# A change to a kernel

A Trainium2 kernel in raw Bass. Each change is traced through the code before it is run; then its result is given, and at the end why.

## The inputs

From the reference program:

~~~python
kernel_name = 'mk_conv_preact_d1_conv_nchw128_r2_c775bd'
_drawn_inputs = setup_inputs
def setup_inputs(seed: int=0):
    np.random.seed(seed)
    _w = jnp.asarray
    def _rec_inputs():
        import jax
        import jax.numpy as jnp
        _gk = jax.random.key(seed)
        x = -0.0002091 + 1 * jax.random.normal(jax.random.fold_in(_gk, 1), (32, 64, 56, 56), jnp.float32)
        return x
    x = _rec_inputs()
    def _L0_conv_setup():
        import jax, jax.numpy as jnp
        import numpy as np
        from jax import lax
        BN_EPS = 1e-05
        W_BITS = 8
        def quantize_weight(w, bits):
            qmax = 2.0 ** (bits - 1) - 1.0
            scale = jnp.max(jnp.abs(w)) / qmax
            wq = jnp.round(w / scale) * scale
            return w + lax.stop_gradient(wq - w)
        def conv3x3(x, w, b):
            y = lax.conv_general_dilated(x, w, window_strides=(1, 1), padding=((1, 1), (1, 1)), dimension_numbers=('NCHW', 'OIHW', 'NCHW'))
            return y + b[None, :, None, None]
        def batchnorm(x, gamma, beta):
            mu = jnp.mean(x, axis=(0, 2, 3), keepdims=True)
            var = jnp.var(x, axis=(0, 2, 3), keepdims=True)
            xhat = (x - mu) * lax.rsqrt(var + BN_EPS)
            return gamma[None, :, None, None] * xhat + beta[None, :, None, None]
        key = jax.random.key(seed)
        ks = jax.random.split(key, 5)
        N, C, H, W = (32, 64, 56, 56)
        x = jax.random.normal(ks[0], (N, C, H, W), dtype=jnp.float32)
        w1 = jax.random.normal(ks[1], (C, C, 3, 3), dtype=jnp.float32) * 0.05
        b1 = jax.random.normal(ks[2], (C,), dtype=jnp.float32) * 0.01
        w2 = jax.random.normal(ks[3], (C, C, 3, 3), dtype=jnp.float32) * 0.05
        b2 = jax.random.normal(ks[4], (C,), dtype=jnp.float32) * 0.01
        return {'x': x, 'w1': w1, 'b1': b1, 'gamma1': jnp.ones((C,), jnp.float32), 'beta1': jnp.zeros((C,), jnp.float32), 'w2': w2, 'b2': b2, 'gamma2': jnp.ones((C,), jnp.float32), 'beta2': jnp.zeros((C,), jnp.float32)}
    _L0_conv_all = _L0_conv_setup()
    _L0_conv_in = {k: v for k, v in _L0_conv_all.items() if k in ('w1', 'b1', 'gamma1', 'beta1', 'w2', 'b2', 'gamma2', 'beta2')}
    del _L0_conv_all
    return {'x': x, 'L0_conv_w1': _L0_conv_in['w1'], 'L0_conv_b1': _L0_conv_in['b1'], 'L0_conv_gamma1': _L0_conv_in['gamma1'], 'L0_conv_beta1': _L0_conv_in['beta1'], 'L0_conv_w2': _L0_conv_in['w2'], 'L0_conv_b2': _L0_conv_in['b2'], 'L0_conv_gamma2': _L0_conv_in['gamma2'], 'L0_conv_beta2': _L0_conv_in['beta2']}
def setup_inputs(seed=0):
    import zlib
    import numpy as np
    out = dict(_drawn_inputs(seed))
    spreads = {'L0_conv_gamma1': (1.0, 0.2),
     'L0_conv_beta1': (0.0, 0.1),
     'L0_conv_gamma2': (1.0, 0.2),
     'L0_conv_beta2': (0.0, 0.1)}
    factors = {}
    for name, (base, spread) in spreads.items():
        noise = np.random.default_rng([zlib.crc32(name.encode()), seed]).standard_normal(out[name].shape)
        drawn = base * np.exp(spread * noise) if base else spread * noise
        out[name] = jnp.asarray(drawn.astype(out[name].dtype))
    for name, factor in factors.items():
        out[name] = (out[name] * factor).astype(out[name].dtype)
    return out
~~~

## The kernel

This version passes the check below. Parts that the changes do not touch are left out, as marked.

~~~python
from contextlib import ExitStack
import concourse.bass as bass
from concourse import mybir
F32 = mybir.dt.float32
F16 = mybir.dt.float16
BF16 = mybir.dt.bfloat16
U32 = mybir.dt.uint32
ALU = mybir.AluOpType
ACT = mybir.ActivationFunctionType
AX = mybir.AxisListType
P = 128
GN_EPS = 1e-5
BN_EPS = 1e-5
QMAX = 127.0
ROUND = 12582912.0
GN_SCALE = 512.0
GN_GAIN = GN_SCALE * 2.0 ** 0.5
BN_SCALE = 64.0
def conv_block_kernel(nc, x, w1, b1, g1, be1, w2, b2, g2, be2, out):
    NIMG, C, H, W = x.shape
    assert C == 64 and H == 56 and W == 56 and NIMG == 32
    NP = NIMG // 2
    PIX = H * W
    J = H // 2
    KB = J + 1
    AREA = 2 * KB * W
    RB = 7
    CH = RB * W
    NQ = J // RB
    NT = C * 9
    RES = 13
    SPILL = NP - RES
    LEAD = 2
    NJ = 2
    NPC = 5
    BUF = (0, 1, 2, 1)
    GN_CHUNK = 8 * W
    NGN = PIX // GN_CHUNK
    PAIR2 = [*range(SPILL, NP), *range(SPILL)]
    SLOT2 = [t + SPILL if t < RES - SPILL else t - (RES - SPILL) for t in range(NP)]
    PAIR3 = [*PAIR2[SPILL:2 * SPILL], PAIR2[NP - 1], *PAIR2[2 * SPILL:NP - 1], *PAIR2[:SPILL]]
    SLOT3 = [*SLOT2[SPILL:2 * SPILL], None, *SLOT2[2 * SPILL:NP - 1], *SLOT2[SPILL:2 * SPILL]]
    FREE = SLOT2[NP - 1]
    IN_PSUM = SPILL
    CUTS = [[0, CH, 2 * CH, 4 * CH, 6 * CH, PIX], [0, 4 * CH, PIX]] + [[0, PIX]] * (NP - 2)
    PARTS = [NQ + 1 if u == IN_PSUM else len(CUTS[u]) - 1 for u in range(NP)]
    FIRST = [sum(PARTS[:u]) for u in range(NP + 1)]
    XPARTS = [PARTS[u - 4] if 4 <= u < 6 else 1 for u in range(NP)]
    XCOUNT = [16 * sum(XPARTS[u % 4:u + 1:4]) for u in range(NP)]
    ACT_MADE = [*((t, j) for t in range(3) for j in range(1, 4)), (4, None)]
    SUMMED = [(4, 0), (4, 2), (4, 3)] + [(t, q) for t in range(5, 13) for q in (1, 0, 2, 3)] + [(13, 0), (13, 2), (14, 0), (14, 2), (15, 0)]
    BN_PLAN = {4: [(0, 0)], 5: [(0, 1), (0, 2)], 6: [(0, 3), (1, 0)], 7: [(1, 1), (1, 2)], 8: [(1, 3), (2, 0)],
               9: [(2, 1), (2, 2)], 10: [(2, 3), (3, 0)], 11: [(3, 1), (3, 2)], 12: [(3, 3)],
               14: [(4, 1), (13, 1), (13, 3), (14, 1)], 15: [(14, 3), (15, 1), (15, 2), (15, 3)]}
    BN_ORDER = [[r for t in sorted(BN_PLAN) for r in BN_PLAN[t]], [(t, q) for t in range(NP) for q in range(NQ)]]
    BN_GROUPS = ((16, 23, 24), (16, 32, 48, 60, 63, 64))
    assert sorted([*SUMMED, *BN_ORDER[0]]) == BN_ORDER[1]
    SPILL_AT = (6, 8, 10)
    LOAD_BEHIND = {0: (5,), 1: (6,), 2: (7, 8), 3: (9, 10), 4: (11,), 5: (12,)}
    with ExitStack() as ctx:
        def sb(name, shape, dt):
            return ctx.enter_context(nc.sbuf_tensor(name, shape, dt))
        def psum(name, shape, dt):
            return ctx.enter_context(nc.psum_tensor(name, shape, dt))
        def sem(name):
            return ctx.enter_context(nc.semaphore(name))
        y1_spill = nc.dram_tensor("y1_spill", [SPILL, P, AREA], F32, kind="Internal").ap()
        y2_spill = nc.dram_tensor("y2_spill", [SPILL, P, PIX], F32, kind="Internal").ap()
        slots = sb("slots", [P, RES, AREA], F32)
# ... lines 70 to 72 left out
        def part(n):
            nonlocal used
            used += n
            assert used <= AREA
            return xa[:, used - n:used]
# ... lines 78 to 93 left out
        wmat = [sb(f"wmat{n}", [P, 9, C], BF16) for n in (1, 2)]
        bn_avg = sb("bn_avg", [P, P], F32)
# ... lines 96 to 110 left out
        gn_b_all = sb("gn_b_all", [P, NP], F32)
        skip_s = sb("skip_s", [P, NP], F32)
        skip_b = sb("skip_b", [P, NP], F32)
        bn_tup = sb("bn_tup", [P, 4 * 2 * NQ, 6], F32)
        bn_mv = sb("bn_mv", [P, 2], F32)
        bn_acc = [sb(f"bn_acc{n}", [P, 2], F32) for n in (1, 2)]
        bn_w = sb("bn_w", [P, 2, 12], F32)
        bn_affine = sb("bn_affine", [P, 2, 2], F32)
        bn_sd = sb("bn_sd", [P, 2], F32)
        conv_ps = psum("conv_ps", [P, 3, 2, 512], F32)
        stat_ps = psum("stat_ps", [P, 512], F32)
        wt_ps = psum("wt_ps", [P, 2 * 512], BF16)
        weights_loaded = [sem(f"weights_loaded{n}") for n in (1, 2)]
        params_loaded = sem("params_loaded")
        consts_set = sem("consts_set")
        eye_made = sem("eye_made")
        ident_made = sem("ident_made")
        averages_made = sem("averages_made")
        setup_chain = sem("setup_chain")
        params_spread = sem("params_spread")
        params_ready = sem("params_ready")
# ... lines 132 to 155 left out
        round_done = [sem(f"round_done{n}") for n in (1, 2)]
# ... lines 157 to 162 left out
        bn_sums = [sem(f"bn_sums{n}") for n in (1, 2)]
        bn_combined = [sem(f"bn_combined{n}") for n in (1, 2)]
# ... lines 165 to 167 left out
        bn_coef_ready = [sem(f"bn_coef_ready{n}") for n in (1, 2)]
        halo_done = sem("halo_done")
        y1_spilled = [sem(f"y1_spilled{n}") for n in range(SPILL)]
        y1_loaded = [sem(f"y1_loaded{n}") for n in range(SPILL)]
        y2_spilled = [sem(f"y2_spilled{n}") for n in range(SPILL)]
        y2_loaded = [sem(f"y2_loaded{n}") for n in range(SPILL)]
        skip_coef = sem("skip_coef")
        x3_loaded = [sem(f"x3_loaded{b}") for b in range(4)]
        u_ready = sem("u_ready")
        sum_ready = sem("sum_ready")
        last_affine = sem("last_affine")
        out_ready = sem("out_ready")
        first_stored = [sem(f"first_stored{n}") for n in range(SPILL + 1)]
        out_stored = sem("out_stored")
        A1, B1, A2 = bn_w[:, 0, 8:9], bn_w[:, 0, 9:10], bn_w[:, 1, 8:9]
        def pair_view(t, i):
            return t[2 * i:2 * i + 2].rearrange("n c h w -> (n c) (h w)")
        def piece(ap, ph, j):
            flat = lambda a: a.rearrange("p s r w -> p s (r w)")
            if ph == 0:
# ... lines 188 to 192 left out
            return [flat(v[:, :, first:stop])]
        def whole(ap, ph):
            return ap[:, 0:PIX] if ph == 0 else ap
        def slot_of(ph, t):
            return slots[:, (t % RES) if ph == 0 else SLOT2[t]]
        def hi_of(t):
            return split[:, t % 2, 0]
        def lo_of(t):
            return split[:, t % 2, 1]
        def round_rows(slot, ph, q):
            if ph == 0:
                v = slot.rearrange("p (s m) -> p s m", s=2)[:, :, W:]
            else:
                v = slot[:, 0:PIX].rearrange("p (s m) -> p s m", s=2)
            return v[:, :, q * CH:(q + 1) * CH]
        x3_buffers = [slots[:, FREE, 0:PIX], *(
            split[:, k].rearrange("p h a -> p (h a)").bitcast(F32)[:, 0:PIX] for k in range(2)), xa[:, 0:PIX]]
        spread_ps = stat_ps[:, 0:C]
        params_ps = stat_ps[:, C:C + 6]
        combined_ps = stat_ps[:, CH + 8:CH + 10]
        def bank_of(ph, t, q, a):
            if (ph, t, q) == (1, NP - 1, NQ - 1):
                return (stat_ps[:, :], wt_ps[:, :].bitcast(F32))[a]
            return conv_ps[:, BUF[q], a]
        def part_of(ap, u, k):
            if u != IN_PSUM:
                return ap[:, CUTS[u][k]:CUTS[u][k + 1]]
            halves = ap.rearrange("p (s m) -> p s m", s=2)
            if k < NQ - 1:
                return halves[:, :, k * CH:(k + 1) * CH]
            return halves[:, k - (NQ - 1), (NQ - 1) * CH:NQ * CH]
        def sums_of(u, k):
            if u != IN_PSUM:
                return part_of(slots[:, SLOT3[u], 0:PIX], u, k)
            if k < NQ - 1:
                return conv_ps[:, BUF[k], :, 0:CH]
            return bank_of(1, NP - 1, NQ - 1, k - (NQ - 1))[:, 0:CH]
        block = ctx.enter_context(nc.Block())
        @block.sync
        def _(sp):
            for n in range(NGN):
                cols = slice(n * GN_CHUNK, (n + 1) * GN_CHUNK)
                sp.dma_start(slots[:, 0, cols], pair_view(x, 0)[:, cols]).then_inc(x0_loaded[n], 16)
            def load_in_quarters(t):
                n = PIX // 4
                for k in range(4):
                    sp.dma_start(slots[:, t, k * n:(k + 1) * n], pair_view(x, t)[:, k * n:(k + 1) * n]).then_inc(x_loaded[t], 16)
            for t in range(1, 4):
                load_in_quarters(t)
            sp.wait_ge(round_done[0], 1)
            load_in_quarters(4)
            for t in range(NP):
# ... lines 245 to 255 left out
                if t in SPILL_AT:
                    n = SPILL_AT.index(t)
                    sp.wait_ge(bn_seen[0], BN_ORDER[0].index((n, NQ - 1)) + 1)
                    sp.dma_start(y1_spill[n], slots[:, n]).then_inc(y1_spilled[n], 16)
                if t - 1 in SPILL_AT:
                    n = SPILL_AT.index(t - 1)
                    sp.wait_ge(y1_spilled[n], 16)
                    sp.dma_start(slots[:, n, 0:PIX], pair_view(x, RES + n)).then_inc(x_loaded[RES + n], 16)
            for t in range(SPILL):
                sp.wait_ge(evacuated[1], NQ * (t + 1))
                sp.dma_start(y2_spill[t], slots[:, SLOT2[t], 0:PIX]).then_inc(y2_spilled[t], 16)
            for t in range(SPILL):
                sp.wait_ge(evacuated[1], NQ * (t + SPILL + 1))
                sp.wait_ge(bn_seen[1], NQ * (t + 1))
                sp.wait_ge(y2_spilled[t], 16)
                sp.dma_start(slots[:, SLOT2[NP - SPILL + t]], y1_spill[t]).then_inc(y1_loaded[t], 16)
            sp.wait_ge(evacuated[1], NQ * (2 * SPILL + 1))
            sp.wait_ge(lo_ready[1], NQ)
            sp.dma_start(x3_buffers[3], pair_view(x, PAIR3[3])).then_inc(x3_loaded[3], 16)
            sp.wait_ge(lo_ready[1], NQ * NP)
            sp.dma_start(x3_buffers[0], pair_view(x, PAIR3[0])).then_inc(x3_loaded[0], 16)
            sp.wait_ge(round_done[1], NQ * (NP - 1))
            sp.dma_start(x3_buffers[1], pair_view(x, PAIR3[1])).then_inc(x3_loaded[1], 16)
            sp.wait_ge(round_done[1], NQ * NP)
            sp.dma_start(x3_buffers[2], pair_view(x, PAIR3[2])).then_inc(x3_loaded[2], 16)
            for u in range(NP):
                dst = pair_view(out, PAIR3[u])
                src = x3_buffers[3] if u == IN_PSUM else slots[:, SLOT3[u], 0:PIX]
                for k in range(PARTS[u]):
                    sp.wait_ge(out_ready, FIRST[u] + k + 1)
                    sp.dma_start(part_of(dst, u, k), part_of(src, u, k)).then_inc(first_stored[u] if u <= SPILL else out_stored, 16)
                    if u < 2:
                        sp.dma_start(part_of(x3_buffers[u], u, k), part_of(pair_view(x, PAIR3[u + 4]), u, k)).then_inc(x3_loaded[u], 16)
                if 1 <= u <= SPILL:
                    n = u - 1
                    sp.wait_ge(first_stored[n], 16 * PARTS[n])
                    sp.dma_start(slots[:, SLOT3[n], 0:PIX], y2_spill[n]).then_inc(y2_loaded[n], 16)
            sp.wait_ge(out_stored, 16 * (NP - 1 - SPILL))
        @block.gpsimd
        def _(pool):
            def evacuation_scale(n):
                pool.wait_ge(qscale_ready, n + 1)
                nc.gpsimd.tensor_scalar(evac_scale[:, n:n + 1], qscale[:, n:n + 1],
                                        1.0 / (GN_SCALE, BN_SCALE)[n], None, ALU.mult).then_inc(evac_scale_ready, 1)
                pool.wait_ge(evac_scale_ready, n + 1)
            nc.gpsimd.memset(identf, 0.0).then_inc(consts_set, 1)
            pool.wait_ge(consts_set, 1)
            nc.gpsimd.memset(ones, 1.0).then_inc(consts_set, 1)
            nc.gpsimd.memset(wmat[1][:, :, :], 0.0).then_inc(consts_set, 1)
            nc.gpsimd.memset(neg_half, -0.5).then_inc(consts_set, 1)
            nc.gpsimd.memset(bn_avg[:, :], 0.0).then_inc(consts_set, 1)
            nc.gpsimd.memset(neg_round, -ROUND).then_inc(consts_set, 1)
            nc.gpsimd.memset(pos_round, ROUND).then_inc(consts_set, 1)
            pool.wait_ge(consts_set, 7)
            evacuation_scale(0)
            pool.wait_ge(eye_made, 1)
            for a in range(4):
                rows = slice(32 * a, 32 * a + 32)
                for h in range(2):
                    cols = slice(C * h + 32 * (a % 2), C * h + 32 * (a % 2) + 32)
                    nc.gpsimd.tensor_scalar(bn_avg[rows, cols], eye[rows, :], 0.5 / (NP * NQ), None,
                                            ALU.mult).then_inc(averages_made, 1)
                    pool.wait_ge(averages_made, 2 * a + h + 1)
            STEPS = 7
            for t in range(NJ, NP):
                m = t % 2
                base = STEPS * (t - NJ)
                tmp = lambda c: gn_tmp[:, m, c:c + 1]
                pool.wait_ge(gn_swapped, t + 1)
                nc.gpsimd.tensor_tensor(tmp(0), gn_mv[:, m, 0:1], gn_swap[:, m, 0:1], ALU.subtract).then_inc(gn_pool, 1)
                nc.gpsimd.tensor_tensor(gn_sum[:, m, :], gn_mv[:, m, :], gn_swap[:, m, :], ALU.add).then_inc(gn_pool, 1)
                pool.wait_ge(gn_pool, base + 1)
                nc.gpsimd.tensor_scalar(tmp(1), tmp(0), tmp(0), 0.5, ALU.mult, ALU.mult).then_inc(gn_pool, 1)
                pool.wait_ge(gn_pool, base + 3)
                nc.gpsimd.tensor_scalar(tmp(2), gn_sum[:, m, 1:2], tmp(1), 2 * GN_EPS, ALU.add, ALU.add).then_inc(gn_pool, 1)
                pool.wait_ge(gn_pool, base + 4)
                nc.gpsimd.tensor_tensor(tmp(3), tmp(2), neg_half, ALU.pow).then_inc(gn_pool, 1)
                pool.wait_ge(gn_pool, base + 5)
                nc.gpsimd.tensor_scalar(tmp(4), tmp(3), tmp(3), tmp(2), ALU.mult, ALU.mult).then_inc(gn_pool, 1)
                pool.wait_ge(gn_pool, base + 6)
                nc.gpsimd.tensor_scalar(tmp(5), tmp(4), -0.5 * GN_GAIN, 1.5 * GN_GAIN, ALU.mult, ALU.add).then_inc(gn_pool, 1)
                pool.wait_ge(gn_pool, base + 7)
                nc.gpsimd.tensor_tensor(gn_s_all[:, t:t + 1], tmp(5), tmp(3), ALU.mult).then_inc(gn_scale_ready, 1)
                pool.wait_ge(gn_scale_ready, t - NJ + 1)
                nc.gpsimd.tensor_scalar(gn_b_all[:, t:t + 1], gn_s_all[:, t:t + 1], gn_sum[:, m, 0:1], -0.5, ALU.mult,
                                        ALU.mult).then_inc(gn_coef_ready, 1)
            evacuation_scale(1)
        @block.scalar
        def _(sc):
            sc.dma_start(wraw[0], w1.rearrange("o i a b -> o (i a b)")).then_inc(weights_loaded[0], 16)
            for r, v in enumerate((b1, g1, be1, b2, g2, be2)):
                sc.dma_start(par_rows[r:r + 1].rearrange("r (h c) -> r h c", h=2),
                             v.rearrange("(r c) -> r c", r=1).unsqueeze(1).to_broadcast([1, 2, C])).then_inc(params_loaded, 16)
            sc.dma_start(wraw[1], w2.rearrange("o i a b -> o (i a b)")).then_inc(weights_loaded[1], 16)
            def affine(ph, t):
                if ph == 0:
                    return ACT.Identity, gn_b_all[:, t:t + 1], gn_s_all[:, t:t + 1]
                return ACT.Relu, B1, A1
            def wait_source(ph, t):
                if ph == 0:
                    sc.wait_ge(gn_coef_ready, t + 1)
                elif t >= NP - SPILL:
                    sc.wait_ge(y1_loaded[t - (NP - SPILL)], 16)
                else:
                    sc.wait_ge(halo_done, 32 * (PAIR2[t] + 1))
            def hi_whole(ph, t):
                func, bias, scale = affine(ph, t)
                wait_source(ph, t)
                nc.scalar.activation(whole(hi_of(t), ph), whole(slot_of(ph, t), ph), func, bias=bias,
                                     scale=scale).then_inc(hi_ready[ph], NQ)
            def hi_piece(ph, t, j):
                func, bias, scale = affine(ph, t)
                if j == 0:
                    wait_source(ph, t)
                for h, a in zip(piece(hi_of(t), ph, j), piece(slot_of(ph, t), ph, j)):
                    ins = nc.scalar.activation(h, a, func, bias=bias, scale=scale)
                ins.then_inc(hi_ready[ph], 1)
            def hi_and_act(t, j):
                hi_piece(0, t, j)
                func, bias, scale = affine(0, t)
                for a in piece(slot_of(0, t), 0, j):
                    ins = nc.scalar.activation(a, a, func, bias=bias, scale=scale)
                ins.then_inc(act_ready, 1)
            def act_whole(t):
                func, bias, scale = affine(0, t)
                a = whole(slot_of(0, t), 0)
                nc.scalar.activation(a, a, func, bias=bias, scale=scale).then_inc(act_ready, 1)
            def evacuate(ph, t, q):
                sc.wait_ge(round_done[ph], NQ * t + q + 1)
                if ph == 1 and q == 0 and t < 2:
                    if t == 0:
                        sc.wait_ge(hi_ready[1], NQ)
                        sc.wait_ge(direct_act[1], NQ)
                    else:
                        sc.wait_ge(lo_ready[1], 2 * NQ)
                dst = round_rows(slot_of(ph, t), ph, q)
                src, bias, scale = conv_ps[:, BUF[q], :, 0:CH], par[:, 3 * ph:3 * ph + 1], evac_scale[:, ph:ph + 1]
                total = None
                if ph == 0 and (t, q) in SUMMED:
                    n = SUMMED.index((t, q))
                    total = ysums[:, 0, n:n + 1]
                if (ph, t, q) == (0, NP - 1, NQ - 1):
                    nc.scalar.activation(dst[:, 1], src[:, 1], ACT.Identity, bias=bias, scale=scale).then_inc(half_taken, 1)
                    sc.wait_ge(half_seen, 1)
                    dst, src = dst[:, 0], src[:, 0]
                nc.scalar.activation(dst, src, ACT.Identity, bias=bias, scale=scale, accum_out=total).then_inc(evacuated[ph], 1)
            def sum_squares(t, q):
                if (t, q) in SUMMED:
                    n = SUMMED.index((t, q))
                    if n >= 2:
                        sc.wait_ge(squared, n - 1)
                    nc.scalar.activation(squares[n % 2], conv_ps[:, BUF[q], :, 0:CH], ACT.Square, bias=par[:, 0:1],
                                         scale=evac_scale[:, 0:1], accum_out=ysums[:, 1, n:n + 1]).then_inc(squared, 1)
            def weight_round(n):
                sc.wait_ge(inverse_ready, n + 1)
                nc.scalar.activation(wraw[n], wraw[n], ACT.Identity, bias=pos_round,
                                     scale=wstat[0:C, n + 2:n + 3]).then_inc(rounded, 1)
            def weight_quantise(n, first, stop):
                if first == 0:
                    sc.wait_ge(rounded, n + 1)
                nc.scalar.activation(wq[n][:, first:stop], wraw[n].rearrange("o (i t) -> o t i", t=9)[:, first:stop], ACT.Identity,
                                     bias=neg_round).then_inc(quantised, 1)
            def gn_sqrt(t):
                sc.wait_ge(gn_var_ready, t + 1)
                nc.scalar.activation(gn_sd[:, :], gn_tmp[:, t % 2, 2:3], ACT.Sqrt).then_inc(gn_sd_ready, 1)
# ... lines 421 to 483 left out
            def bn_sqrt(ph):
                sc.wait_ge(bn_var_ready[ph], 1)
                nc.scalar.activation(bn_sd[:, ph:ph + 1], bn_w[:, ph, 3:4], ACT.Sqrt, scale=-1.0).then_inc(bn_sd_ready[ph], 1)
            bn_sqrt(0)
            sc.wait_ge(bn_coef_ready[0], 1)
            sc.wait_ge(evac_scale_ready, 2)
            for j in range(4):
                hi_piece(1, 0, j)
# ... lines 492 to 496 left out
            evacuate(1, 0, 2)
            hi_piece(1, 1, 3)
            for t in range(1, NP):
                evacuate(1, t - 1, 3)
                if t + 1 < NP:
                    hi_whole(1, t + 1)
                    for q in range(3):
                        evacuate(1, t, q)
            bn_sqrt(1)
            sc.wait_ge(skip_coef, 3)
            for u in range(NP):
                if u >= 6:
                    if u - 4 == IN_PSUM:
                        sc.wait_ge(first_stored[IN_PSUM], 16 * PARTS[IN_PSUM])
                    else:
                        sc.wait_ge(out_ready, FIRST[u - 3])
                    sc.dma_start(x3_buffers[u % 4], pair_view(x, PAIR3[u])).then_inc(x3_loaded[u % 4], 16)
                if u >= NP - SPILL:
                    sc.wait_ge(y2_loaded[u - (NP - SPILL)], 16)
                bias, scale = skip_b[:, PAIR3[u]:PAIR3[u] + 1], A2
                if u == IN_PSUM:
                    sc.wait_ge(last_affine, 1)
                    bias, scale = bn_w[:, 1, 11:12], bn_w[:, 1, 10:11]
                for k in range(PARTS[u]):
                    y = sums_of(u, k)
                    nc.scalar.activation(y, y, ACT.Identity, bias=bias, scale=scale).then_inc(u_ready, 1)
        @block.vector
        def _(dve):
            def chain(semaphore):
                n = 0
                def step(ins):
                    nonlocal n
                    n += 1
                    ins.then_inc(semaphore, 1)
                    dve.wait_ge(semaphore, n)
                return step
# ... lines 533 to 545 left out
            def weight_absmax(n):
                dve.wait_ge(weights_loaded[n], 16)
                setup_step(nc.vector.tensor_reduce(wabs[0:C, n:n + 1], wraw[n], AX.X, ALU.max, apply_absolute_value=True))
                dve.wait_ge(consts_set, 7)
                nc.vector.tensor_scalar(wabsb, ones[0:C, :], wabs[0:C, n:n + 1], None, ALU.mult).then_inc(absmax_ready, 1)
            def weight_scale(n):
                dve.wait_ge(absmax_spread, n + 1)
                setup_step(nc.vector.tensor_reduce(wstat[:, n:n + 1], spread_ps, AX.X, ALU.max))
                nc.vector.tensor_scalar(qscale[:, n:n + 1], wstat[:, n:n + 1], 1.0 / QMAX, None, ALU.mult).then_inc(qscale_ready, 1)
                dve.wait_ge(qscale_ready, n + 1)
                nc.vector.reciprocal(wstat[:, n + 2:n + 3], qscale[:, n:n + 1]).then_inc(inverse_ready, 1)
# ... lines 557 to 568 left out
            def conv1_matrix():
                dve.wait_ge(transposed, 1)
                nc.vector.tensor_copy(wmat[0][:, :, :].rearrange("p t o -> p (t o)"), wt_ps[:, 0:NT]).then_inc(wmat_ready, 1)
            def conv2_matrix():
                dve.wait_ge(transposed, 2)
                nc.vector.tensor_scalar(wmat[1][:, :, :].rearrange("p t o -> p (t o)"), wt_ps[:, 0:NT], pow2[:, 0:1], None,
                                        ALU.mult).then_inc(wmat_ready, 1)
            def gn_stats(t, first=0, stop=NGN):
                m = t % 2
                if first == 0:
# ... lines 579 to 588 left out
            def gn_aggregate(t):
                m = t % 2
                dve.wait_ge(gn_tuples, t + 1)
                if t >= 2:
                    dve.wait_ge(gn_coef_ready, t - 1)
                nc.vector.bn_aggr(gn_mv[:, m, :], gn_tup[:, m].rearrange("p a b -> p (a b)")).then_inc(gn_aggregated, 1)
                dve.wait_ge(gn_aggregated, t + 1)
                nc.vector.stream_shuffle(gn_swap[:, m, :], gn_mv[:, m, :], [n ^ 1 for n in range(32)]).then_inc(gn_swapped, 1)
# ... lines 597 to 615 left out
            def apart(ph, t, j):
                return (t < 2 and j == 0) if ph == 0 else t == 0
            def area_of(ph, t, j):
                if apart(ph, t, j):
                    return slots[:, RES - 1] if ph == 0 else xa
                return slot_of(ph, t)
# ... lines 622 to 646 left out
            def act_and_lo(ph, t, j=None):
                act(ph, t, j)
                lo(ph, t, j)
            bn_steps = [chain(s) for s in bn_step]
            taken = [0, 0]
            def bn_stats(ph, *rounds):
                for t, q in rounds:
                    n = taken[ph]
                    assert BN_ORDER[ph][n] == (t, q)
                    g = sum(n >= stop for stop in BN_GROUPS[ph])
                    first = BN_GROUPS[ph][g - 1] if g else 0
                    if n == first and g:
                        dve.wait_ge(bn_sums[ph], g)
                    last = (ph, t, q) == (0, NP - 1, NQ - 1)
                    raw = last or (ph, t) == (1, NP - 1)
                    if raw:
                        dve.wait_ge(round_done[ph], NQ * t + q + 1)
                        dve.wait_ge(evac_scale_ready, ph + 1)
                        rows = [bank_of(ph, t, q, s)[:, 0:CH] for s in range(2)]
                    else:
                        dve.wait_ge(evacuated[ph], NQ * t + q + 1)
                        rows = [round_rows(slot_of(ph, t), ph, q)[:, s] for s in range(2)]
                    for s in range(2):
                        if last and s == 1:
                            ins.then_inc(half_seen, 1)
                            dve.wait_ge(half_taken, 1)
                        ins = nc.vector.bn_stats(bn_tup[:, 2 * (n - first) + s, :], rows[s])
                    ins.then_inc(bn_seen[ph], 1)
                    taken[ph] += 1
                    if n + 1 == BN_GROUPS[ph][g]:
                        bn_accumulate(ph, first, n + 1, raw)
# ... lines 678 to 694 left out
            def bn_add_summed():
                step = bn_steps[0]
                dve.wait_ge(evacuated[0], NQ * (NP - 1) + 1)
                dve.wait_ge(squared, len(SUMMED))
                step(nc.vector.tensor_reduce(ytotal, ysums, AX.X, ALU.add))
                step(nc.vector.scalar_tensor_tensor(out=bn_acc[0][:, :], in0=ytotal, scalar=0.5 / CH, in1=bn_acc[0][:, :],
                                                    op0=ALU.mult, op1=ALU.add))
            def bn_coefficients(ph):
                step = chain(bn_chain[ph])
                v = lambda c: bn_w[:, ph, c:c + 1]
                mean, neg_mean, neg_var, root = v(0), v(4), v(3), v(5)
                half_gamma, beta = bn_affine[:, ph, 0:1], bn_affine[:, ph, 1:2]
                dve.wait_ge(bn_combined[ph], 1)
                step(nc.vector.tensor_copy(bn_w[:, ph, 0:2], combined_ps))
                step(nc.vector.scalar_tensor_tensor(out=v(2), in0=mean, scalar=mean, in1=v(1), op0=ALU.mult, op1=ALU.subtract))
                nc.vector.tensor_scalar(neg_var, v(2), 0.0, BN_EPS, ALU.min, ALU.subtract).then_inc(bn_var_ready[ph], 1)
                step(nc.vector.tensor_scalar(neg_mean, mean, -1.0, None, ALU.mult))
                dve.wait_ge(bn_sd_ready[ph], 1)
                step(nc.vector.reciprocal(root, bn_sd[:, ph:ph + 1]))
                nc.vector.tensor_tensor(v(7), root, half_gamma, ALU.mult)
                step(nc.vector.scalar_tensor_tensor(out=v(6), in0=root, scalar=root, in1=neg_var, op0=ALU.mult, op1=ALU.mult))
                step(nc.vector.scalar_tensor_tensor(out=v(8), in0=v(6), scalar=3.0, in1=v(7), op0=ALU.add, op1=ALU.mult))
                shift = nc.vector.scalar_tensor_tensor(out=v(9), in0=v(8), scalar=neg_mean, in1=beta, op0=ALU.mult, op1=ALU.add)
                if ph == 0:
                    shift.then_inc(bn_coef_ready[0], 1)
                else:
                    nc.vector.tensor_scalar(v(10), v(8), evac_scale[:, 1:2], None, ALU.mult)
                    step(shift)
                    nc.vector.tensor_scalar(skip_b[:, :], gn_b_all[:, :], v(9), None, ALU.add).then_inc(skip_coef, 1)
                    dve.wait_ge(skip_coef, 3)
                    i = PAIR3[IN_PSUM]
                    nc.vector.tensor_scalar(v(11), v(8), par[:, 3:4], skip_b[:, i:i + 1], ALU.mult, ALU.add).then_inc(last_affine, 1)
            def skip_coefficients():
                nc.vector.tensor_scalar(skip_s[:, :], gn_s_all[:, :], 1.0 / GN_SCALE, None, ALU.mult).then_inc(skip_coef, 1)
                nc.vector.tensor_scalar(gn_b_all[:, :], gn_b_all[:, :], 1.0 / GN_SCALE, None, ALU.mult).then_inc(skip_coef, 1)
                dve.wait_ge(skip_coef, 2)
# ... lines 731 to 821 left out
            for t in range(1, NP):
                bn_stats(1, (t - 1, 3))
                if t == 1:
                    skip_coefficients()
                if t + 1 < NP:
                    act_and_lo(1, t + 1)
                bn_stats(1, (t, 0), (t, 1), (t, 2))
            bn_stats(1, (NP - 1, 3))
            bn_coefficients(1)
            for u in range(NP):
                i = PAIR3[u]
                dve.wait_ge(x3_loaded[u % 4], XCOUNT[u])
                for k in range(PARTS[u]):
                    xs, y = part_of(x3_buffers[u % 4], u, k), sums_of(u, k)
                    dst = xs if u == IN_PSUM else y
                    dve.wait_ge(u_ready, FIRST[u] + k + 1)
                    nc.vector.scalar_tensor_tensor(out=y, in0=xs, scalar=skip_s[:, i:i + 1], in1=y, op0=ALU.mult,
                                                   op1=ALU.add).then_inc(sum_ready, 1)
                    dve.wait_ge(sum_ready, FIRST[u] + k + 1)
                    nc.vector.scalar_tensor_tensor(out=dst, in0=y, scalar=0.0, in1=xs, op0=ALU.max, op1=ALU.add).then_inc(out_ready, 1)
        @block.tensor
        def _(pe):
            def keep_warm(n, count):
                for _ in range(count):
                    nc.tensor.matmul(conv_ps[:, 0, 0, 0:CH], wmat[n][:, 0:2, :].rearrange("p t o -> p (t o)"),
                                     wmat[n][:, :, :].rearrange("p t o -> p (t o)")[:, 0:CH], start=True, stop=True)
            def spread_absmax(n):
                pe.wait_ge(absmax_ready, n + 1)
                nc.tensor.transpose(spread_ps, wabsb, identf).then_inc(absmax_spread, 1)
            def weight_transposes(n):
                for tap in range(9):
                    if tap in (0, 5):
                        pe.wait_ge(quantised, 2 * n + (1 if tap == 0 else 2))
                    for h in range(2):
                        mm = nc.tensor.transpose(wt_ps[C * h:C * h + C, tap * C:tap * C + C], wq[n][:, tap, :], identb)
                mm.then_inc(transposed, 1)
            TAPS = ((1, 1), (1, 0), (1, 2), (0, 1), (0, 0), (0, 2), (2, 1), (2, 0), (2, 2))
            def one_tile(ph, t, n, part, q, a, b, last):
# ... lines 860 to 878 left out
            hi_all, lo_all = split[:, :, 0], split[:, :, 1]
            def conv(ph, t, pieced=False, after=None):
                for q in range(NQ):
                    if q == 3 and (ph, t) == (1, NP - 1):
                        pe.wait_ge(bn_combined[0], 1)
                    elif q == 3:
                        pe.wait_ge(evacuated[ph], t * NQ + 2)
                    elif t >= 1:
                        pe.wait_ge(evacuated[ph], t * NQ + (-3, 0, -1)[q])
                    earlier = (t, 1) if q == 3 else (t - 1, (0, 3, 2)[q])
                    if ph == 0 and earlier in SUMMED:
                        pe.wait_ge(squared, SUMMED.index(earlier) + 1)
                    for part, ready in ((hi_all, hi_ready), (lo_all, lo_ready)):
                        if pieced:
                            pe.wait_ge(ready[ph], NQ * t + q + 1)
                        elif q == 0:
                            pe.wait_ge(ready[ph], t * NQ + NQ)
                        for n in range(9):
                            for a in range(2):
                                for b in range(2):
                                    mm = one_tile(ph, t, n, part, q, a, b, n == 8 and part is lo_all)
                    mm.then_inc(round_done[ph], 1)
                    if after and q in after:
                        after[q]()
            pe.wait_ge(ident_made, 1)
            pe.wait_ge(consts_set, 7)
            spread_absmax(0)
            keep_warm(1, 10)
            pe.wait_ge(qscale_ready, 1)
            pe.wait_ge(params_loaded, 6 * 16)
            nc.tensor.transpose(params_ps, par_rows[0:6], identf[0:6, 0:6]).then_inc(params_spread, 1)
            weight_transposes(0)
            keep_warm(1, 2)
            pe.wait_ge(wmat_ready, 1)
            for t in range(NPC):
                conv(0, t, True)
            for t in range(NPC, NP - 4):
                conv(0, t)
            conv(0, NP - 4, False, {2: lambda: spread_absmax(1)})
            conv(0, NP - 3)
            conv(0, NP - 2, False, {2: lambda: weight_transposes(1)})
            conv(0, NP - 1)
            def bn_combine(ph):
                pe.wait_ge(averages_made, 8)
                pe.wait_ge(bn_sums[ph], len(BN_GROUPS[ph]) - 1)
                if ph == 1:
                    pe.wait_ge(bn_seen[1], NQ * NP)
                nc.tensor.matmul(combined_ps, bn_avg[:, :], bn_acc[ph][:, :], start=True, stop=False)
                pe.wait_ge(bn_sums[ph], len(BN_GROUPS[ph]))
                nc.tensor.matmul(combined_ps, bn_avg[:, :], bn_mv[:, :], start=False, stop=True).then_inc(bn_combined[ph], 1)
            pe.wait_ge(evacuated[0], NQ * NP - 3)
            pe.wait_ge(squared, len(SUMMED))
            pe.wait_ge(wmat_ready, 2)
            keep_warm(1, 16)
            bn_combine(0)
            keep_warm(1, 18)
            pe.wait_ge(evacuated[0], NQ * NP)
            conv(1, 0, True)
            conv(1, 1, True)
            for t in range(2, NP):
                conv(1, t)
            bn_combine(1)
_INS = ['x', 'L0_conv_w1', 'L0_conv_b1', 'L0_conv_gamma1', 'L0_conv_beta1',
        'L0_conv_w2', 'L0_conv_b2', 'L0_conv_gamma2', 'L0_conv_beta2']
def kernel(**inputs):
    import numpy as _np
    import concourse.bacc as _bacc
    from concourse import mybir as _mybir
    from concourse.bass_utils import run_bass_kernel_spmd as _run
    nc = _bacc.Bacc("TRN2", target_bir_lowering=False, num_devices=1)
    arrays, args = {}, []
    for name in _INS:
        a = _np.ascontiguousarray(inputs[name])
        arrays[f"in_{name}_dram"] = a
        args.append(nc.dram_tensor(f"in_{name}_dram", a.shape, _mybir.dt.from_np(a.dtype), kind="ExternalInput").ap())
    shape = inputs["x"].shape
    args.append(nc.dram_tensor("out_0_dram", shape, _mybir.dt.float32, kind="ExternalOutput").ap())
    conv_block_kernel(nc, *args)
    r = _run(nc, [arrays], core_ids=[0])
    return r.results[0]["out_0_dram"]
~~~

## The check

Each version is built for the chip and then run in the instruction-level simulator with its race detector on. The run must end, and the outputs must be finite and agree with the reference within bounds. A version can fail by a data race, a semaphore race, a deadlock, NaN or inf, wrong values, a read of memory that it has not written, or a refusal by the build. The simulator fills memory that was never written with NaN and refuses most reads of bytes that still belong to an earlier tile. The race detector takes semaphore waits and drains, with what follows from them, as order. Queue order serves between TensorE's matmuls and transposes, except in the row-tile case below; on another engine it does not order a compute instruction's write after an earlier compute instruction's read, whatever the distance. It also counts as data races, when nothing orders them, two engines on one PSUM bank and 32-partition quadrant, reads included; two matmuls from different row tiles of one tiling mode into one bank and quadrant; and two Pool instructions in which different Q7 cores both read or both write the same 16 partitions, the cores being counted from each operand's start partition. A wait on an engine's compute instruction covers its earlier compute instructions. Most reads of SBUF or PSUM bytes last written under another tensor's name are refused, padding included.

## Change 1, to the kernel above

~~~diff
--- before.py
+++ after.py
@@ -38,14 +38,16 @@
     NGN = PIX // GN_CHUNK
     PAIR2 = [*range(SPILL, NP), *range(SPILL)]
     SLOT2 = [t + SPILL if t < RES - SPILL else t - (RES - SPILL) for t in range(NP)]
-    PAIR3 = [*PAIR2[SPILL:2 * SPILL], PAIR2[NP - 1], *PAIR2[2 * SPILL:NP - 1], *PAIR2[:SPILL]]
-    SLOT3 = [*SLOT2[SPILL:2 * SPILL], None, *SLOT2[2 * SPILL:NP - 1], *SLOT2[SPILL:2 * SPILL]]
+    IN_PSUM = 1
+    RELOAD_INTO = (0, 2, 3)
+    PAIR3 = [PAIR2[SPILL], PAIR2[NP - 1], *PAIR2[SPILL + 1:NP - 1], *PAIR2[:SPILL]]
+    SLOT3 = [SLOT2[SPILL], None, *SLOT2[SPILL + 1:NP - 1], *SLOT2[SPILL:2 * SPILL]]
     FREE = SLOT2[NP - 1]
-    IN_PSUM = SPILL
-    CUTS = [[0, CH, 2 * CH, 4 * CH, 6 * CH, PIX], [0, 4 * CH, PIX]] + [[0, PIX]] * (NP - 2)
-    PARTS = [NQ + 1 if u == IN_PSUM else len(CUTS[u]) - 1 for u in range(NP)]
+    CUTS0 = [0, CH, 2 * CH, 4 * CH, 6 * CH, PIX]
+    PARTS = [len(CUTS0) - 1] + [NQ] * (NP - 1)
     FIRST = [sum(PARTS[:u]) for u in range(NP + 1)]
-    XPARTS = [PARTS[u - 4] if 4 <= u < 6 else 1 for u in range(NP)]
+    STORE_OF = [1, 1, 2, 2] + [NQ] * (NP - 6) + [2, 1]
+    XPARTS = [PARTS[0] if u == 4 else 1 for u in range(NP)]
     XCOUNT = [16 * sum(XPARTS[u % 4:u + 1:4]) for u in range(NP)]
     ACT_MADE = [*((t, j) for t in range(3) for j in range(1, 4)), (4, None)]
     SUMMED = [(4, 0), (4, 2), (4, 3)] + [(t, q) for t in range(5, 13) for q in (1, 0, 2, 3)] + [(13, 0), (13, 2), (14, 0), (14, 2), (15, 0)]
@@ -117,9 +119,9 @@
         bn_w = sb("bn_w", [P, 2, 12], F32)
         bn_affine = sb("bn_affine", [P, 2, 2], F32)
         bn_sd = sb("bn_sd", [P, 2], F32)
-        conv_ps = psum("conv_ps", [P, 3, 2, 512], F32)
-        stat_ps = psum("stat_ps", [P, 512], F32)
-        wt_ps = psum("wt_ps", [P, 2 * 512], BF16)
+        conv_ps = psum("conv_ps", [P, NQ, 2, 512], F32)
+        stat_ps = conv_ps[:, NQ - 1, 0]
+        wt_ps = conv_ps[:, NQ - 1, 1].bitcast(BF16)
         weights_loaded = [sem(f"weights_loaded{n}") for n in (1, 2)]
         params_loaded = sem("params_loaded")
         consts_set = sem("consts_set")
@@ -174,6 +176,10 @@
         skip_coef = sem("skip_coef")
         x3_loaded = [sem(f"x3_loaded{b}") for b in range(4)]
         u_ready = sem("u_ready")
+        diag_clear = sem("diag_clear")
+        diag_ready = sem("diag_ready")
+        seeded = sem("seeded")
+        skip_added = sem("skip_added")
         sum_ready = sem("sum_ready")
         last_affine = sem("last_affine")
         out_ready = sem("out_ready")
@@ -212,21 +218,23 @@
         combined_ps = stat_ps[:, CH + 8:CH + 10]
         def bank_of(ph, t, q, a):
             if (ph, t, q) == (1, NP - 1, NQ - 1):
-                return (stat_ps[:, :], wt_ps[:, :].bitcast(F32))[a]
+                return conv_ps[:, NQ - 1, a]
             return conv_ps[:, BUF[q], a]
-        def part_of(ap, u, k):
-            if u != IN_PSUM:
-                return ap[:, CUTS[u][k]:CUTS[u][k + 1]]
-            halves = ap.rearrange("p (s m) -> p s m", s=2)
-            if k < NQ - 1:
-                return halves[:, :, k * CH:(k + 1) * CH]
-            return halves[:, k - (NQ - 1), (NQ - 1) * CH:NQ * CH]
-        def sums_of(u, k):
-            if u != IN_PSUM:
-                return part_of(slots[:, SLOT3[u], 0:PIX], u, k)
-            if k < NQ - 1:
-                return conv_ps[:, BUF[k], :, 0:CH]
-            return bank_of(1, NP - 1, NQ - 1, k - (NQ - 1))[:, 0:CH]
+        def part_of(ap, u, first, stop):
+            if u == 0:
+                return ap[:, CUTS0[first]:CUTS0[stop]]
+            if u == IN_PSUM:
+                return ap.rearrange("p (s m) -> p s m", s=2)[:, :, first * CH:stop * CH]
+            return ap[:, 2 * first * CH:2 * stop * CH]
+        def banked(ap, u, k):
+            if u == IN_PSUM:
+                return part_of(ap, u, k, k + 1)
+            return part_of(ap, u, k, k + 1).rearrange("p (s m) -> p s m", s=2)
+        def sums_in(k):
+            return conv_ps[:, k, :, 0:CH]
+        def out_of(u):
+            return x3_buffers[u % 4] if u == IN_PSUM else slots[:, SLOT3[u], 0:PIX]
+        skip_diag = [wmat[0][:, :, :].rearrange("p t o -> p (t o)").bitcast(F32)[:, P * n:P * n + P] for n in range(2)]
         block = ctx.enter_context(nc.Block())
         @block.sync
         def _(sp):
@@ -278,19 +286,33 @@
             sp.dma_start(x3_buffers[1], pair_view(x, PAIR3[1])).then_inc(x3_loaded[1], 16)
             sp.wait_ge(round_done[1], NQ * NP)
             sp.dma_start(x3_buffers[2], pair_view(x, PAIR3[2])).then_inc(x3_loaded[2], 16)
-            for u in range(NP):
-                dst = pair_view(out, PAIR3[u])
-                src = x3_buffers[3] if u == IN_PSUM else slots[:, SLOT3[u], 0:PIX]
-                for k in range(PARTS[u]):
-                    sp.wait_ge(out_ready, FIRST[u] + k + 1)
-                    sp.dma_start(part_of(dst, u, k), part_of(src, u, k)).then_inc(first_stored[u] if u <= SPILL else out_stored, 16)
-                    if u < 2:
-                        sp.dma_start(part_of(x3_buffers[u], u, k), part_of(pair_view(x, PAIR3[u + 4]), u, k)).then_inc(x3_loaded[u], 16)
-                if 1 <= u <= SPILL:
-                    n = u - 1
-                    sp.wait_ge(first_stored[n], 16 * PARTS[n])
-                    sp.dma_start(slots[:, SLOT3[n], 0:PIX], y2_spill[n]).then_inc(y2_loaded[n], 16)
-            sp.wait_ge(out_stored, 16 * (NP - 1 - SPILL))
+            def store(u):
+                for first in range(0, PARTS[u], STORE_OF[u]):
+                    stop = first + STORE_OF[u]
+                    sp.wait_ge(out_ready, FIRST[u] + stop)
+                    sp.dma_start(part_of(pair_view(out, PAIR3[u]), u, first, stop),
+                                 part_of(out_of(u), u, first, stop)).then_inc(first_stored[u] if u <= SPILL else out_stored, 16)
+                    if u == 0:
+                        sp.dma_start(part_of(x3_buffers[0], u, first, stop),
+                                     part_of(pair_view(x, PAIR3[4]), u, first, stop)).then_inc(x3_loaded[0], 16)
+            def wait_stored(u):
+                sp.wait_ge(first_stored[u], 16 * (PARTS[u] // STORE_OF[u]))
+            def reload_sums(n):
+                wait_stored(RELOAD_INTO[n])
+                sp.dma_start(slots[:, SLOT3[RELOAD_INTO[n]], 0:PIX], y2_spill[n]).then_inc(y2_loaded[n], 16)
+            store(0)
+            store(1)
+            reload_sums(0)
+            store(2)
+            wait_stored(IN_PSUM)
+            sp.dma_start(x3_buffers[1], pair_view(x, PAIR3[5])).then_inc(x3_loaded[1], 16)
+            store(3)
+            reload_sums(1)
+            store(4)
+            reload_sums(2)
+            for u in range(5, NP):
+                store(u)
+            sp.wait_ge(out_stored, 16 * sum(PARTS[u] // STORE_OF[u] for u in range(SPILL + 1, NP)))
         @block.gpsimd
         def _(pool):
             def evacuation_scale(n):
@@ -340,6 +362,19 @@
                 nc.gpsimd.tensor_scalar(gn_b_all[:, t:t + 1], gn_s_all[:, t:t + 1], gn_sum[:, m, 0:1], -0.5, ALU.mult,
                                         ALU.mult).then_inc(gn_coef_ready, 1)
             evacuation_scale(1)
+            pool.wait_ge(round_done[0], NQ * NP)
+            for n in range(2):
+                nc.gpsimd.memset(skip_diag[n], 0.0).then_inc(diag_clear, 1)
+            pool.wait_ge(diag_clear, 2)
+            pool.wait_ge(skip_coef, 1)
+            for u in range(1, NP):
+                if u >= 3:
+                    pool.wait_ge(skip_added, NQ * (u - 2))
+                i = PAIR3[u]
+                for h in range(2):
+                    half = slice(C * h, C * h + C)
+                    nc.gpsimd.tensor_scalar(skip_diag[u % 2][half, half], bn_avg[half, half], skip_s[half, i:i + 1],
+                                            2.0 * NP * NQ, ALU.mult, ALU.mult).then_inc(diag_ready, 1)
         @block.scalar
         def _(sc):
             sc.dma_start(wraw[0], w1.rearrange("o i a b -> o (i a b)")).then_inc(weights_loaded[0], 16)
@@ -503,23 +538,32 @@
                     for q in range(3):
                         evacuate(1, t, q)
             bn_sqrt(1)
+            def first_affine(k):
+                y = part_of(out_of(0), 0, k, k + 1)
+                nc.scalar.activation(y, y, ACT.Identity, bias=skip_b[:, PAIR3[0]:PAIR3[0] + 1], scale=A2).then_inc(u_ready, 1)
+            def seed(u, k):
+                if u == IN_PSUM:
+                    src, bias, scale = sums_in(k), bn_w[:, 1, 11:12], bn_w[:, 1, 10:11]
+                else:
+                    sc.wait_ge(out_ready, FIRST[u - 1] + k + 1)
+                    src, bias, scale = banked(out_of(u), u, k), skip_b[:, PAIR3[u]:PAIR3[u] + 1], A2
+                nc.scalar.activation(sums_in(k), src, ACT.Identity, bias=bias, scale=scale).then_inc(seeded, 1)
             sc.wait_ge(skip_coef, 3)
-            for u in range(NP):
-                if u >= 6:
-                    if u - 4 == IN_PSUM:
-                        sc.wait_ge(first_stored[IN_PSUM], 16 * PARTS[IN_PSUM])
-                    else:
-                        sc.wait_ge(out_ready, FIRST[u - 3])
-                    sc.dma_start(x3_buffers[u % 4], pair_view(x, PAIR3[u])).then_inc(x3_loaded[u % 4], 16)
+            first_affine(0)
+            first_affine(1)
+            sc.wait_ge(last_affine, 1)
+            for k in range(3):
+                seed(IN_PSUM, k)
+                first_affine(k + 2)
+            seed(IN_PSUM, 3)
+            for u in range(2, NP):
                 if u >= NP - SPILL:
                     sc.wait_ge(y2_loaded[u - (NP - SPILL)], 16)
-                bias, scale = skip_b[:, PAIR3[u]:PAIR3[u] + 1], A2
-                if u == IN_PSUM:
-                    sc.wait_ge(last_affine, 1)
-                    bias, scale = bn_w[:, 1, 11:12], bn_w[:, 1, 10:11]
-                for k in range(PARTS[u]):
-                    y = sums_of(u, k)
-                    nc.scalar.activation(y, y, ACT.Identity, bias=bias, scale=scale).then_inc(u_ready, 1)
+                for k in range(NQ):
+                    if k == NQ - 1 and 6 <= u + 3 < NP:
+                        sc.wait_ge(out_ready, FIRST[u])
+                        sc.dma_start(x3_buffers[(u + 3) % 4], pair_view(x, PAIR3[u + 3])).then_inc(x3_loaded[(u + 3) % 4], 16)
+                    seed(u, k)
         @block.vector
         def _(dve):
             def chain(semaphore):
@@ -828,17 +872,21 @@
                 bn_stats(1, (t, 0), (t, 1), (t, 2))
             bn_stats(1, (NP - 1, 3))
             bn_coefficients(1)
-            for u in range(NP):
-                i = PAIR3[u]
+            dve.wait_ge(x3_loaded[0], XCOUNT[0])
+            for k in range(PARTS[0]):
+                xs, y = part_of(x3_buffers[0], 0, k, k + 1), part_of(out_of(0), 0, k, k + 1)
+                dve.wait_ge(u_ready, k + 1)
+                nc.vector.scalar_tensor_tensor(out=y, in0=xs, scalar=skip_s[:, PAIR3[0]:PAIR3[0] + 1], in1=y, op0=ALU.mult,
+                                               op1=ALU.add).then_inc(sum_ready, 1)
+                dve.wait_ge(sum_ready, k + 1)
+                nc.vector.scalar_tensor_tensor(out=y, in0=y, scalar=0.0, in1=xs, op0=ALU.max, op1=ALU.add).then_inc(out_ready, 1)
+            for u in range(1, NP):
                 dve.wait_ge(x3_loaded[u % 4], XCOUNT[u])
-                for k in range(PARTS[u]):
-                    xs, y = part_of(x3_buffers[u % 4], u, k), sums_of(u, k)
-                    dst = xs if u == IN_PSUM else y
-                    dve.wait_ge(u_ready, FIRST[u] + k + 1)
-                    nc.vector.scalar_tensor_tensor(out=y, in0=xs, scalar=skip_s[:, i:i + 1], in1=y, op0=ALU.mult,
-                                                   op1=ALU.add).then_inc(sum_ready, 1)
-                    dve.wait_ge(sum_ready, FIRST[u] + k + 1)
-                    nc.vector.scalar_tensor_tensor(out=dst, in0=y, scalar=0.0, in1=xs, op0=ALU.max, op1=ALU.add).then_inc(out_ready, 1)
+                for k in range(NQ):
+                    dve.wait_ge(skip_added, NQ * (u - 1) + k + 1)
+                    nc.vector.scalar_tensor_tensor(out=banked(out_of(u), u, k), in0=sums_in(k), scalar=0.0,
+                                                   in1=banked(x3_buffers[u % 4], u, k), op0=ALU.max,
+                                                   op1=ALU.add).then_inc(out_ready, 1)
         @block.tensor
         def _(pe):
             def keep_warm(n, count):
@@ -923,9 +971,10 @@
                 pe.wait_ge(bn_sums[ph], len(BN_GROUPS[ph]) - 1)
                 if ph == 1:
                     pe.wait_ge(bn_seen[1], NQ * NP)
-                nc.tensor.matmul(combined_ps, bn_avg[:, :], bn_acc[ph][:, :], start=True, stop=False)
+                nc.tensor.matmul(combined_ps, bn_avg[:, :], bn_acc[ph][:, :], start=ph == 0, stop=False, skip_group_check=ph == 1)
                 pe.wait_ge(bn_sums[ph], len(BN_GROUPS[ph]))
-                nc.tensor.matmul(combined_ps, bn_avg[:, :], bn_mv[:, :], start=False, stop=True).then_inc(bn_combined[ph], 1)
+                nc.tensor.matmul(combined_ps, bn_avg[:, :], bn_mv[:, :], start=False, stop=True,
+                                 skip_group_check=ph == 1).then_inc(bn_combined[ph], 1)
             pe.wait_ge(evacuated[0], NQ * NP - 3)
             pe.wait_ge(squared, len(SUMMED))
             pe.wait_ge(wmat_ready, 2)
@@ -938,6 +987,21 @@
             for t in range(2, NP):
                 conv(1, t)
             bn_combine(1)
+            pe.wait_ge(bn_sums[1], len(BN_GROUPS[1]))
+            for _ in range(40):
+                nc.tensor.matmul(conv_ps[:, NQ - 1, 1, CH + 8:512], wmat[1][:, 0:2, :].rearrange("p t o -> p (t o)"),
+                                 wmat[1][:, :, :].rearrange("p t o -> p (t o)")[:, 0:512 - CH - 8], start=False, stop=True,
+                                 skip_group_check=True)
+            for u in range(1, NP):
+                pe.wait_ge(diag_ready, 2 * u)
+                pe.wait_ge(x3_loaded[u % 4], XCOUNT[u])
+                for k in range(NQ):
+                    pe.wait_ge(seeded, NQ * (u - 1) + k + 1)
+                    xs = banked(x3_buffers[u % 4], u, k)
+                    for h in range(2):
+                        mm = nc.tensor.matmul(sums_in(k)[:, h], skip_diag[u % 2], xs[:, h], start=False, stop=True,
+                                              skip_group_check=True)
+                    mm.then_inc(skip_added, 1)
 _INS = ['x', 'L0_conv_w1', 'L0_conv_b1', 'L0_conv_gamma1', 'L0_conv_beta1',
         'L0_conv_w2', 'L0_conv_b2', 'L0_conv_gamma2', 'L0_conv_beta2']
 def kernel(**inputs):
~~~

### Trace

1. Hunks in order.
- Constants: `IN_PSUM = 1`, `RELOAD_INTO`, new `PAIR3`, `SLOT3`, `PARTS`, `STORE_OF`, `XPARTS`.
- PSUM: one `conv_ps` of 4×2 banks; `stat_ps` is bank (3,0), `wt_ps` bank (3,1).
- Semaphores `diag_clear`, `diag_ready`, `seeded`, `skip_added`.
- Helpers `part_of`, `banked`, `sums_in`, `out_of`; `skip_diag` inside `wmat[0]`.
- SP: stores and reloads.
- Pool: builds `skip_diag`.
- ACT: `first_affine`, `seed` into PSUM, x3 loads.
- DVE: one op per round for u ≥ 1.
- PE: `bn_combine(1)` without start, 40 filler matmuls, skip matmuls with `start=False`.

2. Constants. PAIR2 = [3..15,0,1,2]; SLOT2 = [3..12,0,1,2,3,4,5]. PAIR3 = [6,2,7..15,0,1,3,4,5], 16 distinct pairs. SLOT3 = [6,None,7..12,0..4,6,7,8]. `RELOAD_INTO` (0,2,3) gives slots 6,7,8, equal to SLOT3[13..15]. PARTS = [5,4,…]; FIRST = 0,5,9,13,…. XCOUNT: u=0..3 16; u=4 96; u=5,6,7 32; u=8 112. Buffer 0 gets 1+5 loads by u=4, which is 96.

3. Space. PSUM is 8 banks of 2 KiB, 16384 bytes a partition, the whole of it, and the earlier 6+1+1 banks. `wmat[0]` holds 576 bf16 = 288 fp32 a row; `skip_diag` takes columns 0:256.

4. Where do the last pair's sums lie? `BUF = (0, 1, 2, 1)` is unchanged. For t=15, q=0,1,2 go to BUF 0,1,2 and `bank_of` sends q=3 to `conv_ps[:, NQ - 1, a]`. `sums_in(k)` is buffer k, so the four rounds match, and `part_of` for `IN_PSUM` takes columns k·392 of each half, as `round_rows` does.

5. Does a seed written by ACT survive? The Trainium skill, PSUM — Partial Sum Buffer, states that ACT writes leave the written-bits alone, that a matmul without start adds where the bit is set and overwrites where it is clear, and that a start clears a whole bank on the quadrants written. So columns 0:392 of all eight banks need set bits. Each bank's last start belongs to its t=15 round, which then accumulates over nine taps; the exact columns are in `one_tile`, left out. No printed matmul after `conv(1, 15)` has a start, which keeps those bits as the round left them.

6. `bn_combine(1)` with `start=ph == 0`: does it add onto the ph 0 result in columns 400:402 of bank (3,0)? The round (1,15,3) is an accumulation into that bank and opens it with a start, clearing bits bank-wide; the round covers 392 columns, so 400:402 stay clear. The first matmul overwrites, the second adds. A start here would have cleared the bits of step 5. The 40 fillers in bank (3,1), columns 400:512, likewise overwrite first and then add finite products of `wmat[1]`; nothing reads them.

7. Bank (3,1) conflicts. DVE reads it in `bn_stats(1, (15, 3))`; `pe.wait_ge(bn_seen[1], NQ * NP)` in `bn_combine(1)` precedes the fillers. ACT touches it in `seed(IN_PSUM, 3)`. What orders that against the fillers? ACT waits `skip_coef` 3 and `last_affine` 1. Both come from DVE in `bn_coefficients(1)`, after `dve.wait_ge(bn_combined[ph], 1)`. `bn_combined[1]` is incremented by the second combine matmul, which comes before the 40 fillers in the PE queue, so it covers none of them. The fillers carry no increment. The next PE increment is `skip_added` 1. Does `seed(IN_PSUM, 3)` wait on anything after it? Its branch `if u == IN_PSUM:` has no wait, and `first_affine(k)` has none. ACT's sequence is first_affine 0, 1, wait `last_affine`, seed 0, first_affine 2, seed 1, first_affine 3, seed 2, first_affine 4, seed 3. No wait on `skip_added` or `out_ready` lies in it. In the other direction, the fillers wait only on `bn_sums[1]`. So PE writes columns 400:512 of bank (3,1) on 128 partitions (the stationary operand is 128 columns wide) while ACT reads and writes columns 0:392 of the same bank and quadrants, unordered. The check counts two engines on one bank and quadrant as a data race, and the same skill page states that disjoint columns collide too.

8. Bank (3,0): PE's combine writes and DVE's `tensor_copy(bn_w[:, ph, 0:2], combined_ps)` precede `last_affine` through `step`; seed 3 follows that wait. Banks 0–2: DVE's raw `bn_stats` reads come before `last_affine` as well.

9. Steady state of bank k. u=2, k=0: seed waits `out_ready` ≥ FIRST[1]+1 = 6, DVE's op for (1,0). PE waits `seeded` ≥ 5; DVE waits `skip_added` ≥ 5. u=8, k=2: `out_ready` ≥ 29+3 = 32, the op for (7,2), as FIRST[7] = 29. u=15, k=3: `seeded` 60, `skip_added` 60. ACT increments `seeded` 4×15 = 60 times. DVE's write to the slot follows ACT's read of it through `seeded` and `skip_added`.

10. `skip_diag`. Memsets follow `round_done[0]` 64, after the last reads of `wmat[0]` by conv1, and write under the tensor's own name. Values: `bn_avg[half, half]` is diagonal 0.5/64; times 128 gives 1, times `skip_s`. Off-diagonal blocks stay zero by `diag_clear` 2. Rewrite at u=3 waits `skip_added` ≥ 4, the end of u=1 on buffer 1. The two halves use partitions 0–63 and 64–127. Rewrites of one half are ordered through PE's `diag_ready` wait. `skip_coef` 1 is the `skip_s` write. `diag_ready` ≥ 2u can be met only after both halves of u, but u=1 and u=2 issue without a wait between, and the Trainium skill, GPSIMD Engine Reference, warns that consecutive Pool instructions are no barrier between cores. Counting cores from each start partition, halves of different u touch the same partitions with the same cores; `bn_avg` was last written behind `averages_made`. A doubt remains here, weaker than step 7.

11. x3 loads. u+3=6 is issued at u=3, k=3, waiting `out_ready` ≥ 13, the end of u=2 on buffer 2. Buffer 1 for u=5 follows `wait_stored(IN_PSUM)`, 64 for four stores. u+3=8 waits FIRST[5] = 21, the end of u=4; u+3=9 waits the end of u=5. The last, 15, waits FIRST[12], the end of u=11 on buffer 3.

12. SP progress. `store(0)` needs `out_ready` 1..5; `reload_sums(0)` 80; `store(2)` waits 11, 13; buffer 1 load precedes `store(3)`. Final count: u=4..13 one store each, u=14 two, u=15 four, 16×16 = 256. No cycle appears, since each reload is issued long before u=13.

13. Weighing. The build fits and the operands are legal; values and counts close. The filler matmuls and `seed(IN_PSUM, 3)` share bank (3,1) with no semaphore path in either direction on any schedule, which ranks above the Pool doubt of step 10. The run is expected to stop on that PSUM bank conflict, a data race.

Verdict before the run: it fails with a data race (chance of passing: 14 in 100).

### Result

The version failed with a data race.

~~~text
PsumBankConflict: PSUM bank conflict (core 0): Activation READ(conv_ps) and the earlier PE WRITE(conv_ps) both use PSUM bank 7, partitions 0-31, and nothing orders them: the earlier instruction is PE instruction #9537 and engine Activation is only synchronized with PE instructions through #9497.
Prior Instruction I-12164 :  PE Matmult out=[dt.float32@conv_ps_set+3984:[[4096, 128], [1, 112]]] in=[dt.bfloat16@wmat2_set:[[576, 128], [1, 112]], dt.bfloat16@wmat2_set:[[576, 128], [1, 128]]] start_tensor_calc=False stop_tensor_calc=True tile_size=(128, 128) tile_position=(0, 0) 
Current Instruction I-1079 : ACT Activation out=[dt.float32@conv_ps_set+3072:[[4096, 128], [512, 2], [1, 392]]] in=[dt.float32@conv_ps_set+3072:[[4096, 128], [512, 2], [1, 392]], dt.float32@bn_w_set+23:[[24, 128], [1, 1]], dt.float32@bn_w_set+22:[[24, 128], [1, 1]], 0] func=ActivationFunctionType.Identity  update:S[seeded]++1
~~~

## Trying a fix

Step 7 found this fault. PSUM bank 7 is bank (3,1) of `conv_ps`; I-12164, PE #9537, is the last of the 40 fillers, and I-1079 is `seed(IN_PSUM, 3)`. #9497 lies exactly 40 earlier, the second combine matmul behind `bn_combined[1]`, so ACT needs a completion signal from the last filler.

~~~diff
--- before.py
+++ after.py
@@ -181,4 +181,5 @@
         seeded = sem("seeded")
         skip_added = sem("skip_added")
+        filler_done = sem("filler_done")
         sum_ready = sem("sum_ready")
         last_affine = sem("last_affine")
@@ -556,4 +557,5 @@
                 seed(IN_PSUM, k)
                 first_affine(k + 2)
+            sc.wait_ge(filler_done, 1)
             seed(IN_PSUM, 3)
             for u in range(2, NP):
@@ -990,7 +992,8 @@
             pe.wait_ge(bn_sums[1], len(BN_GROUPS[1]))
             for _ in range(40):
-                nc.tensor.matmul(conv_ps[:, NQ - 1, 1, CH + 8:512], wmat[1][:, 0:2, :].rearrange("p t o -> p (t o)"),
-                                 wmat[1][:, :, :].rearrange("p t o -> p (t o)")[:, 0:512 - CH - 8], start=False, stop=True,
-                                 skip_group_check=True)
+                mm = nc.tensor.matmul(conv_ps[:, NQ - 1, 1, CH + 8:512], wmat[1][:, 0:2, :].rearrange("p t o -> p (t o)"),
+                                      wmat[1][:, :, :].rearrange("p t o -> p (t o)")[:, 0:512 - CH - 8], start=False, stop=True,
+                                      skip_group_check=True)
+            mm.then_inc(filler_done, 1)
             for u in range(1, NP):
                 pe.wait_ge(diag_ready, 2 * u)
~~~

The increment on the last filler covers all 40, and ACT's wait stands before its only unordered use of bank (3,1). The fillers wait for nothing that ACT does later, so no cycle arises. The new semaphore counts once to 1. Remaining risk lies in later rounds that the stopped run never reached: the Pool halves of step 10 from u=3 on and the written-bits under the seeds; both recount as sound. Chance of passing: 80 in 100.

The patched version passed the check.

The run confirms the missing order: one increment on the last filler and one ACT wait suffice for the check. The patched version was not run on a chip. This is a cure, not a quieter check. It gives up only the overlap of the fillers with `seed(IN_PSUM, 3)`; the seeds of u=2 and later already came after the fillers, through `out_ready` and `skip_added`, and seeds 0 to 2 and every `first_affine` may still overlap them. The printed lines show no second place to mend.

## Why change 1 failed

The rule is in the check: two engines on one PSUM bank and quadrant need order. The Trainium skill, PSUM — Partial Sum Buffer, agrees: disjoint columns still collide, raising an error and corrupting reads, so a run on the chip would be harmed if the two overlapped in time (not run). Before the change no matmul followed the second combine matmul, so the chain from `bn_combined[1]` through `last_affine` covered all of PE's writes.

The trace in hindsight. Step 7 decided it. Steps 5 and 6 rested on the left-out `one_tile` for where each start falls and which columns it writes; step 10 rested on the left-out making of `eye` for a diagonal `bn_avg`. The patched version keeps these lines and passes, which settles steps 5, 6 and the Pool doubt of step 10 for the simulator only.

To carry over. When filler matmuls are added into spare columns of a PSUM bank that another engine uses, check that a semaphore on the last filler, or on a later PE matmul or drain, orders them against that engine's next access to the bank; disjoint columns within one bank and quadrant give no protection.
